# A change to a kernel

A Trainium2 kernel in raw Bass. Each change is traced through the code before it is run; then its result is given, and at the end why.

## The inputs

From the reference program:

~~~python
kernel_name = 'mk_conv_preact_d2_conv_nchw384_34d6cf'
~~~

The reference program's inputs, by name, type and shape:

~~~text
x: float32 [8, 384, 64, 64]
L0_conv_Wq: float32 [384, 384]
L0_conv_bq: float32 [384]
L0_conv_Wk: float32 [384, 384]
L0_conv_bk: float32 [384]
L0_conv_Wv: float32 [384, 384]
L0_conv_bv: float32 [384]
L0_conv_Wfc: float32 [384, 384]
L0_conv_bfc: float32 [384]
L1_conv_fft_filter: float32 [384, 8, 5]
L1_conv_w_in: float32 [384, 384]
L1_conv_w_dw: float32 [384, 1, 3, 3]
L1_conv_w_out: float32 [384, 192]
~~~

## The kernel

This version passes the check below. Parts that the changes do not touch are left out, as marked.

~~~python
import math
import numpy as np
import concourse.bass as bass
from concourse import mybir
from contextlib import ExitStack
B, C, H, W = 8, 384, 64, 64
NTOK = H * W
P = 128
KB = C // P
CHUNK = 512
NCH = NTOK // CHUNK
ROWS = CHUNK // W
TPC = CHUNK // P
NT = NCH * TPC
HEADS, HD = 6, 64
HALF = C // 2
ROT = HALF // 2
GROUP = C // 32
PATCH = 8
HP, WP = H + 2, W + 2
TAPS = 9
PE_TAPS, PE_BLOCKS = 1, 2
PE_LAST = (6, 6)
POOL_TAPS = 6
EARLY = [(1, 0), (2, 0), (1, 1), (3, 0), (2, 1), (4, 0), (3, 1), (5, 0), (4, 1), (5, 1)]
LATE = [(6, 2), (6, 0), (7, 2), (7, 0), (8, 2), (8, 0), (6, 1), (7, 1), (8, 1)]
NE = len(EARLY)
ND = NE + len(LATE)
LAST = [(6, 2), (6, 0), (7, 2), (7, 0), (8, 2), (8, 0), (6, 1), (7, 1), (8, 1)]
ND_IMAGE = (NCH - 1) * ND + len(LAST)
GN_EPS = 1e-5
NORM_EPS = 1e-6
THETA = 10000.0
GBLOCKS = [(k, m) for m in range(KB) for k in range(KB) if abs(k - m) <= 1]
# ... lines 35 to 42 left out
    def source_sin(ang):
        s = np.sin(ang)
        return np.concatenate([s[..., nf:], -s[..., :nf]], axis=-1)
# ... lines 46 to 96 left out
def build_program(nc, x, wqkv_t, bqk, bv, wfc_t, bfc, filt, w_in_t, w_dw, w_out_t,
                  cos_h, sin_h, cs_w, mats, gavg, rowpick, out, images=B):
    fp32, fp32r = mybir.dt.float32, mybir.dt.float32r
    ALU, ACT, AX = mybir.AluOpType, mybir.ActivationFunctionType, mybir.AxisListType
# ... lines 101 to 103 left out
    x1_dram = nc.dram_tensor("x1_scratch", (images, C, NTOK), fp32, kind="Internal").ap()
    x1_v = x1_dram.rearrange("b (k p) (c n) -> b p k c n", p=P, n=CHUNK)
    ctx = ExitStack()
    with ctx:
        def sb(name, shape, dt=fp32):
            return ctx.enter_context(nc.sbuf_tensor(name, shape, dt))
        def sem(name):
            return ctx.enter_context(nc.semaphore(name))
# ... lines 112 to 115 left out
        ident, headmask, phi, phi_t, sel = (t_mats[:, j, :] for j in range(5))
        t_gavg = sb("t_gavg", [P, len(GBLOCKS), P])
        t_rowpick = sb("t_rowpick", [P, 2])
        ones_r = sb("ones_r", [P, P], fp32r)
# ... lines 120 to 146 left out
        counted = sb("counted", [P, 32])
        ksum = sb("ksum", [P, KB])
        nrm = sb("nrm", [P, TPC * HEADS])
        big = sb("big", [P, KB * HP * WP])
        q_all = big[:, 0:NT * C].rearrange("p (t c) -> p t c", c=C)
        first_x = big[:, 0:KB * NTOK].rearrange("p (c k n) -> p c k n", c=NCH, k=KB)
        filt_img = big[:, :].rearrange("p (k y z) -> p k y z", k=KB, z=WP)
        xr = sb("xr", [P, 2, KB, CHUNK])
        def overlay(*variants):
            made = []
            for variant in variants[:-1]:
                with ExitStack() as inner:
                    made.append([inner.enter_context(nc.sbuf_tensor(n, s, d)) for n, s, d in variant])
            made.append([sb(n, s, d) for n, s, d in variants[-1]])
            return made
        (kbc, mout_hi, mout_lo, qt_hi), (x_hi, x_lo) = overlay(
            [("kbc", [P, C], fp32), ("mout_hi", [P, KB, C], fp32r), ("mout_lo", [P, KB, C], fp32r),
             ("qt_hi", [P, 2, KB, CHUNK], fp32r)],
            [("x_hi", [P, 2, KB, CHUNK], fp32r), ("x_lo", [P, 2, KB, CHUNK], fp32r)])
        (kvfix, kdiag, kv_t), (qt_lo, ), (xa, ) = overlay(
            [("kvfix", [P, KB, P], fp32), ("kdiag", [P, KB, P], fp32), ("kv_t", [P, KB, P], fp32)],
            [("qt_lo", [P, 2, KB, CHUNK], fp32r)],
            [("xa", [P, 2, KB, CHUNK], fp32)])
        (w_raw, ), (qn, proj), (t1, t2, kt), (tb, gb, prod, gel) = overlay(
            [("w_raw", [P, KB, 3 * C], fp32)],
            [("qn", [P, 2, TPC, C], fp32), ("proj", [P, CHUNK], fp32)],
            [("t1", [P, 2, 2, 2, HALF], fp32), ("t2", [P, 2, 2, 2, HALF], fp32), ("kt", [P, 2, C], fp32)],
            [("tb", [P, 2, C], fp32), ("gb", [P, 2, C], fp32), ("prod", [P, 4, CHUNK], fp32),
             ("gel", [P, 2, CHUNK], fp32)])
        wout_raw = w_raw[:, 2, C:3 * C].rearrange("p (a n) -> p a n", a=2)
        vt = sb("vt", [P, 2, KB, P + 1])
        bank = [ctx.enter_context(nc.psum_tensor(f"bank{j}", [P, 512], fp32)) for j in range(8)]
        KVB = 6
        ABANK = ((0, 1, 2), (3, 4, 7))
        DFTB, INVB, OUTB = 2, 3, 4
        ACCB = (6, 7, 5)
        s_init = sem("s_init")
        s_cst = sem("s_cst")
        s_tab = sem("s_tab")
        s_late = sem("s_late")
        s_first = [sem(f"s_first{c}") for c in range(NCH)]
        s_raw = sem("s_raw")
        s_filter = sem("s_filter")
        s_split = sem("s_split")
        s_link = sem("s_link")
        s_xa = [sem(f"s_xa{j}") for j in range(2)]
        s_xr = [sem(f"s_xr{j}") for j in range(2)]
        s_proj = sem("s_proj")
        s_sum = sem("s_sum")
        s_st = [sem(f"s_st{j}") for j in range(2)]
        s_stat = sem("s_stat")
        s_x1s = sem("s_x1s")
        s_nrm = sem("s_nrm")
        s_hi = sem("s_hi")
        s_lo = sem("s_lo")
        s_xfree = sem("s_xfree")
        s_qkv = sem("s_qkv")
        s_rope = sem("s_rope")
        s_add = sem("s_add")
        s_exp = sem("s_exp")
        s_elu = sem("s_elu")
        s_v = sem("s_v")
        s_kv = sem("s_kv")
        s_kd = sem("s_kd")
        s_kp = sem("s_kp")
        s_ka = sem("s_ka")
        s_prod = sem("s_prod")
        s_nd = sem("s_nd")
        s_qn = sem("s_qn")
        s_qnp = sem("s_qnp")
        s_mlo = sem("s_mlo")
        s_tp = sem("s_tp")
        s_qt = sem("s_qt")
        s_ql = sem("s_ql")
        s_out = sem("s_out")
        s_res = sem("s_res")
        s_gs = sem("s_gs")
        s_gp = sem("s_gp")
        s_ga = sem("s_ga")
        s_tm = sem("s_tm")
        s_t = sem("s_t")
        s_dft = sem("s_dft")
        s_f = sem("s_f")
# ... lines 230 to 236 left out
        s_gel = sem("s_gel")
        s_gate = sem("s_gate")
        s_rnd = sem("s_rnd")
        s_rest = sem("s_rest")
        s_past = sem("s_past")
        AHEAD = {s_lo: 6, s_xfree: 2, s_rope: 2, s_v: 2, s_kv: 2, s_tp: 6, s_ql: 2, s_qnp: 1, s_res: 6, s_t: 2,
                 s_dft: 2, s_f: 2, s_inv: 2, s_img: 2, s_x1s: 2, s_out: 6, s_elu: 2, s_qn: 1,
                 s_gate: 2, s_gel: 2, s_rest: 2, s_st[0]: 16, s_st[1]: 16}
        def steps(total, body):
            for c in range(total):
                body(c, c // 2, c, c % 2)
        def within(edge, a, b, off=0):
            return edge is None or a <= edge + off < b
        def chunk_of(view, i, c):
            return view[ds(i, 1), :, :, ds(c, 1), :].rearrange("b p k c n -> (b p) k (c n)")
        SPLIT = [(0, HALF, HD ** -0.5), (HALF, 2 * HALF, 1.0), (2 * HALF, 3 * HALF, HD ** -0.5),
                 (3 * HALF, 4 * HALF, 1.0), (4 * HALF, 6 * HALF, 1.0)]
        TG = 2
        NCST = 7
        def slot_of(q):
            return q if q < 4 else q - 3
        def by_patches(ap):
            return ap.rearrange("p (r w s) -> p w r s", r=ROWS, s=16)
        def out_bank(c, m):
            if c == NCH - 1:
                return (ACCB[2], ACCB[0])[m % 2]
            return INVB if c == NCH - 2 and m == 1 else OUTB
        def dw_count(i, c, step, last=False):
            return i * ND_IMAGE + c * ND + ((LAST if last else EARLY + LATE).index(step) + 1)
        block = ctx.enter_context(nc.Block())
        @block.sync
        def _(sp):
            def first_load(c):
                sp.dma_start(first_x[:, c], x_v[0, :, :, c, :]).then_inc(s_first[c], 16)
            sp.dma_start(w_raw[:, :, :], wqkv_t.rearrange("(k p) n -> p k n", p=P)).then_inc(s_raw, 16)
            for c in range(3):
                first_load(c)
            sp.wait_ge(s_split, 1)
            sp.dma_start(w_raw[:, 0, C:3 * C], bqk[0:1, :].to_broadcast([P, 2 * C])).then_inc(s_raw, 16)
            sp.dma_start(w_raw[:, :, 0:C], w_in_t.rearrange("(k p) n -> p k n", p=P)).then_inc(s_raw, 16)
            for dst, src in ((t_mats, mats), (t_gavg, gavg), (t_rowpick, rowpick), (bfc_c, bfc), (wdw, w_dw),
                             (wout_raw, w_out_t)):
# ... lines 279 to 283 left out
            for c in range(2):
                sp.dma_start(xa[:, c], x_v[0, :, :, c, :]).then_inc(s_xa[c], 16)
            for dst, src in ((t_csw, cs_w), (t_cosh, cos_h), (t_sinh, sin_h)):
                sp.dma_start(dst[:], src).then_inc(s_tab, 16)
            sp.dma_start(bv_bc[:], bv[0:1, :].to_broadcast([P, C])).then_inc(s_late, 16)
            sp.dma_start(wfc[:], wfc_t.rearrange("(k p) n -> p k n", p=P)).then_inc(s_late, 16)
            def wait(sem, value):
                sp.wait_ge(sem, value)
                sp.sem_inc(s_past, 1)
            for i in range(images):
                def load_next(c, h, par):
                    wait(s_stat, i * 8 + c + (NCH - 1))
                    wait(s_st[par], (i * 8 + 1) * 16)
                    sp.dma_start(xr[:, par], chunk_of(x_v, (i + 1) & (images - 1), c)).then_inc(s_xr[par], 16)
                load_next(0, 0, 0)
                load_next(1, 0, 1)
                def load_a(c, h, edge, par):
                    wait(s_lo, (i * 16 + c) * 3 + 9)
                    sp.dma_start(xa[:, par], chunk_of(x_v, i, c + 2)).then_inc(s_xa[par], 16)
                    load_next(c + 2, h + 1, par)
                steps(NCH - 2, load_a)
                def part_b(c, h, edge, par):
                    if within(edge, 0, NCH, -2):
                        wait(s_res, (i * 16 + c) * 3 + 3)
                        if c - 2 < NCH - 1:
                            wait(s_sum, i * (NCH - 1) + c - 1)
                        sp.dma_start(chunk_of(x1_v, i, c - 2), xr[:, par]).then_inc(s_st[par], 16)
                    if within(edge, 0, NCH):
                        wait(s_x1s, i * 8 + c + 1)
                        wait(s_st[par], (i * 8 + h + 1) * 16)
                        if edge in (0, 1):
                            wait(s_stat, i * 8 + c + (2 * NCH - 1))
                        sp.dma_start(xr[:, par], chunk_of(x_v, i, c)).then_inc(s_xr[par], 16)
                steps(NCH + 2, part_b)
                wait(s_x1s, i * 8 + (NCH + 2))
                def load_c(c, h, par):
                    wait(s_lo, (i * 16 + c + NCH) * 3 + 3)
                    wait(s_st[par], (i * 8 + h + 2) * 16)
                    sp.dma_start(xa[:, par], chunk_of(x1_v, i, c)).then_inc(s_xa[par], 16)
                for u in range(2):
                    wait(s_out, (i * 16 + (NCH - 1 + u)) * 3 + 6)
                    load_c(u, 0, u)
                def part_c(c, h, edge, par):
                    if within(edge, 0, NCH, 2):
                        load_c(c + 2, h + 1, par)
                    if edge in (NCH - 2, NCH - 1) and i + 1 < images:
                        wait(s_lo, (i * 16 + c + (NCH + 2)) * 3 + 3)
                        sp.dma_start(xa[:, par], chunk_of(x_v, i + 1, c - (NCH - 2)))\
                            .then_inc(s_xa[par], 16)
# ... lines 333 to 339 left out
            for par in range(2):
                wait(s_xa[par], images * 8 * 16)
                wait(s_st[par], (images * 8 + 1) * 16)
        @block.gpsimd
        def _(gp):
            nc.gpsimd.memset(fsel[:], 0.0)
            nc.gpsimd.memset(vt[:], 1.0)
            nc.gpsimd.memset(g_top[:].bitcast(fp32), 0.0)
            for j, (s, n) in enumerate(AHEAD.items()):
                nc.gpsimd.memset(counted[:, j:j + 1], 0.0).then_inc(s, n)
            nc.gpsimd.memset(counted[:, len(AHEAD):], 0.0).then_inc(s_init, 1)
            def low_part(m, k, par, patches=False):
                gp.wait_ge(s_hi, m * 3 + (k + 1))
                dst, src, hi = x_lo[:, par, k], xa[:, par, k], x_hi[:, par, k].bitcast(fp32)
                if patches:
                    dst, hi = (ap.rearrange("p (w r s) -> p w r s", r=ROWS, s=16) for ap in (dst, hi))
                    src = by_patches(src)
                nc.gpsimd.tensor_tensor(dst, src, hi, ALU.subtract).then_inc(s_lo, 1)
            def rotated_sum(T, p2):
                gp.wait_ge(s_rope, T + 3)
                a = t1[:, p2].rearrange("p b s (t f) -> p (b s) t f", t=2)
                b = t2[:, p2].rearrange("p b s (t f) -> p (b s) t f", t=2)
                nc.gpsimd.tensor_tensor(a, a, b[:, :, ::-1, :], ALU.add).then_inc(s_add, 1)
            for k in range(KB):
                low_part(0, k, 0)
            for i in range(images):
                rotated_sum(i * NT, 0)
                def part_a(c, h, edge, par):
                    T = (i * 8 + c) * 4
                    for j in range(TPC):
                        if j < KB and within(edge, 0, NCH, 1):
                            low_part(i * 16 + c + 1, j, 1 - par)
                        if j < TPC - 1 or within(edge, 0, NCH, 1):
                            rotated_sum(T + j + 1, (j + 1) % 2)
                steps(NCH, part_a)
                gp.wait_ge(s_ka, i * 5 + 1)
                gp.sem_inc(s_past, 1)
                def times_ksum(c, par):
                    n = i * 8 + c
                    gp.wait_ge(s_tp, n * 3 + 3)
                    nc.gpsimd.tensor_tensor(qn[:, par], q_all[:, ds(c * 4, 4), :],
                                            kbc[:, :].unsqueeze(1).to_broadcast([P, TPC, C]), ALU.mult)\
                        .then_inc(s_prod, 1)
                gp.wait_ge(s_tp, i * NCH * 3 + 3)
                nc.gpsimd.tensor_tensor(qn[:, 0, 0:TG], q_all[:, 0:TG, :],
                                        kbc[:, :].unsqueeze(1).to_broadcast([P, TG, C]), ALU.mult).then_inc(s_prod, 1)
                def part_b(c, h, edge, par):
                    n = i * 8 + c
                    gp.wait_ge(s_nd, n * 3 + 3)
                    gp.sem_inc(s_past, 1)
                    nc.gpsimd.tensor_tensor(qn[:, par, 0:TG].rearrange("p t (h d) -> p (t h) d", d=HD),
                                            q_all[:, ds(c * 4, TG), :].rearrange("p t (h d) -> p (t h) d", d=HD),
                                            nrm[:, 0:TG * HEADS].unsqueeze(2).to_broadcast([P, TG * HEADS, HD]), ALU.mult)\
                        .then_inc(s_qnp, 1)
                    if within(edge, 0, NCH, 1):
                        times_ksum(c + 1, 1 - par)
                    if c > 0:
                        gp.wait_ge(s_xr[1 - par], (i * 12 + 5 + (c - 1) // 2) * 16)
                        gp.wait_ge(s_proj, i * (NCH - 1) + c)
                        nc.gpsimd.tensor_tensor(xr[:, 1 - par, 2], xr[:, 1 - par, 2], proj[:, :], ALU.add).then_inc(s_sum, 1)
                steps(NCH, part_b)
                gp.wait_ge(s_qn, i * NCH + (NCH + 1))
                gp.sem_inc(s_past, 1)
                gp.wait_ge(s_qnp, i * NCH + (NCH + 1))
                gp.sem_inc(s_past, 1)
                nc.gpsimd.memset(filt_img[:, :, 0:HP:HP - 1, :], 0.0)
                nc.gpsimd.memset(filt_img[:, :, 1:HP - 1, 0:WP:WP - 1], 0.0).then_inc(s_brd, 1)
                gp.wait_ge(s_lo, (i * 16 + NCH + 1) * 3 + 6)
                gp.sem_inc(s_past, 1)
                def add_product(c, q):
                    n = i * 8 + c
                    gp.wait_ge(s_tap, n * POOL_TAPS + (q + 1))
                    if q > 1:
                        gp.wait_ge(s_padd, n * (POOL_TAPS - 1) + (q - 1))
                    nc.gpsimd.tensor_tensor(prod[:, 0], prod[:, 0], prod[:, slot_of(q)], ALU.add).then_inc(s_padd, 1)
                def gated_rest(c):
                    n = i * 8 + c
                    gp.wait_ge(s_rnd, n * 2 + 1)
                    nc.gpsimd.tensor_tensor(g_half[:, :], gel[:, 1], g_top[:, :].bitcast(fp32), ALU.subtract).then_inc(s_rest, 1)
                    gp.wait_ge(s_rnd, n * 2 + 2)
                    nc.gpsimd.tensor_tensor(g_lo[:, :], gel[:, 0], g_hi[:, :].bitcast(fp32), ALU.subtract).then_inc(s_rest, 1)
                def part_c(c, h, edge, par):
                    if within(edge, 0, NCH, -1):
                        for q in range(1, POOL_TAPS - 1):
                            add_product(c - 1, q)
                    if c >= 2:
                        gated_rest(c - 2)
                    if within(edge, 0, NCH, -1):
                        add_product(c - 1, POOL_TAPS - 1)
                    if within(edge, 0, NCH if i + 1 < images else NCH - 1):
                        for k in range(KB):
                            low_part(i * 16 + c + (NCH + 1), k, 1 - par, patches=(edge != NCH - 1))
                steps(NCH + 2, part_c)
        @block.scalar
        def _(act):
            act.wait_ge(s_init, 1)
            def normalise(loads, par):
                act.wait_ge(s_xa[par], loads * 16)
                for k in range(KB):
                    nc.scalar.activation(xa[:, par, k], xa[:, par, k], ACT.Identity, bias=shift[:, 1, k:k + 1],
                                         scale=rstd[:, 1, k:k + 1]).then_inc(s_nrm, 1)
            def high_part(m, par, patches=False):
                act.wait_ge(s_xfree, m + 1)
                for k in range(KB):
                    act.wait_ge(s_nrm, m * 3 + (k + 1))
                    dst, src = x_hi[:, par, k], xa[:, par, k]
                    if patches:
                        dst, src = dst.rearrange("p (w r s) -> p w r s", r=ROWS, s=16), by_patches(src)
                    nc.scalar.activation(dst, src, ACT.Copy).then_inc(s_hi, 1)
            def tile_a(T, p2):
                act.wait_ge(s_add, T + 1)
                nc.scalar.activation(t2[:, p2], t1[:, p2], ACT.Exp).then_inc(s_exp, 1)
                act.wait_ge(s_qkv, T * 3 + 3)
                act.wait_ge(s_kv, T + 1)
                nc.scalar.activation(vt[:, p2, :, 0:P], bank[ABANK[p2][2]][:, 0:C].rearrange("p (k n) -> p k n", k=KB),
                                     ACT.Copy).then_inc(s_v, 1)
                act.wait_ge(s_exp, T * 2 + 1)
                nc.scalar.activation(t1[:, p2], t1[:, p2], ACT.Relu).then_inc(s_exp, 1)
            def group_root(f):
                act.wait_ge(s_gs, f * 11 + 5)
                nc.scalar.activation(gstd[:, :, :], gvar[:, :, :], ACT.Sqrt).then_inc(s_ga, 1)
            group_root(0)
            high_part(0, 0)
            for i in range(images):
                tile_a(i * NT, 0)
                def part_a(c, h, edge, par):
                    T = (i * 8 + c) * 4
                    for j in range(TPC):
                        if j == 0 and within(edge, 0, NCH, 1):
                            high_part(i * 16 + c + 1, 1 - par)
                        if j < TPC - 1 or within(edge, 0, NCH, 1):
                            tile_a(T + j + 1, (j + 1) % 2)
                steps(NCH, part_a)
                act.wait_ge(s_kp, i * 5 + 1)
                nc.scalar.activation(kbc[:, :], bank[0][:, 0:C], ACT.Copy).then_inc(s_ka, 1)
                act.wait_ge(s_kp, i * 5 + 2)
                nc.scalar.activation(kv_t[:, :, :], bank[1][:, 0:C].rearrange("p (k n) -> p k n", k=KB), ACT.Copy)\
                    .then_inc(s_ka, 1)
                for j in range(KB):
                    act.wait_ge(s_kp, i * 5 + 3 + j)
                    nc.scalar.activation(mout_hi[:, j], bank[2 + j][:, 0:C], ACT.Copy).then_inc(s_ka, 1)
                def part_b(c, h, edge, par):
                    n = i * 8 + c
                    act.wait_ge(s_out, (i * 16 + c) * 3 + 3)
                    for j in range(KB):
                        if j == KB - 1 and c > 0:
                            act.wait_ge(s_out, (i * 16 + c) * 3 + 6)
                            act.wait_ge(s_sum, i * (NCH - 1) + (c - 1))
                            nc.scalar.activation(proj[:, :], bank[4 + 3 * (1 - par)][:, :], ACT.Identity,
                                                 bias=bfc_c[:, 2:3]).then_inc(s_proj, 1)
                        act.wait_ge(s_tp, n * 3 + (j + 7))
                        nc.scalar.activation(qt_hi[:, par, j], bank[(par + j) % 2][:, :], ACT.Copy).then_inc(s_qt, 1)
                steps(NCH, part_b)
                group_root(i + 1)
                def copy_t(T, p2):
                    act.wait_ge(s_tm, T + 1)
                    act.wait_ge(s_dft, T + 1)
                    nc.scalar.activation(tb[:, p2], bank[p2][:, 0:C], ACT.Copy).then_inc(s_t, 1)
                def copy_img(T, c, j):
                    act.wait_ge(s_inv, T + 3)
                    dst = filt_img[:, :, ds(c * ROWS + 1, ROWS), 1 + 16 * j:17 + 16 * j]
                    src = bank[INVB][:, 0:C].rearrange("p (k r s) -> p k r s", k=KB, s=16)
                    nc.scalar.activation(dst, src, ACT.Copy).then_inc(s_img, 1)
                def gelu(c, last):
                    n = i * 8 + c
                    act.wait_ge(s_rest, n * 2 + 2)
                    act.wait_ge(s_dw, dw_count(i, c, (8, 2), last))
                    nc.scalar.activation(gel[HD:P, 1], bank[ACCB[2]][0:HD, :], ACT.Gelu).then_inc(s_gel, 1)
                    act.wait_ge(s_dw, dw_count(i, c, (8, 0), last))
                    nc.scalar.activation(gel[:, 0], bank[ACCB[0]][:, :], ACT.Gelu).then_inc(s_gel, 1)
                def round_gated(c):
                    n = i * 8 + c
                    act.wait_ge(s_out, (i * 16 + c) * 3 + 3 * (NCH + 2))
                    act.wait_ge(s_gate, n * 2 + 3)
                    nc.scalar.activation(g_top[HD:P, :], gel[HD:P, 1], ACT.Copy)
                    nc.scalar.activation(gel[0:HD, 1].bitcast(fp32r), gel[HD:P, 1], ACT.Copy).then_inc(s_rnd, 1)
                    act.wait_ge(s_gate, n * 2 + 4)
                    nc.scalar.activation(g_hi[:, :], gel[:, 0], ACT.Copy).then_inc(s_rnd, 1)
                def product(c, q, first=False):
                    n = i * 8 + c
                    if q == 0:
                        act.wait_ge(s_img, n * 4 + 6)
                        if not first:
                            act.wait_ge(s_dw, dw_count(i, c - 1, (6, 2)))
                    if q != slot_of(q):
                        act.wait_ge(s_padd, n * (POOL_TAPS - 1) + slot_of(q))
                    nc.scalar.activation(prod[:, slot_of(q)].rearrange("p (r s) -> p r s", s=W),
                                         filt_img[:, 2, ds(c * ROWS + q // 3, ROWS), q % 3:q % 3 + W], ACT.Copy,
                                         scale=wdw[:, 2, q:q + 1]).then_inc(s_tap, 1)
# ... lines 529 to 533 left out
                def part_c(c, h, edge, par):
                    T = (i * 8 + c) * 4
# ... lines 536 to 570 left out
        def _(dve):
# ... lines 572 to 577 left out
            def link(ins):
                count[0] += 1
                ins.then_inc(s_link, 1)
                dve.wait_ge(s_link, count[0])
            def split(hi, lo, raw, scale):
                link(nc.vector.tensor_scalar(hi, raw, scale, None, ALU.mult))
                return nc.vector.scalar_tensor_tensor(lo, raw, scale, hi.bitcast(fp32), ALU.mult, ALU.subtract)
# ... lines 585 to 587 left out
            def first_stats(c):
                dve.wait_ge(s_first[c], 16)
                for k in range(KB):
                    ins = nc.vector.bn_stats(bn_x[:, k, c, :], first_x[:, c, k])
                ins.then_inc(s_stat, 1)
# ... lines 593 to 610 left out
                def nxt(ins, k):
                    ins.then_inc(s_gs, 1)
                    dve.wait_ge(s_gs, g + k)
# ... lines 614 to 636 left out
            def convolution_constants():
                for k in range(PE_BLOCKS):
                    for q in range(PE_LAST[k]):
                        nc.vector.tensor_scalar(tapdiag[:, sum(PE_LAST[:k]) + q], ident, wdw[:, k, q:q + 1], None, ALU.mult)
                dve.wait_ge(s_filter, 1)
                nc.vector.tensor_copy(fsel[:], bank[6][:, 0:C]).then_inc(s_split, 1)
            def normalise(s, loads, par):
                dve.wait_ge(s_xa[par], loads * 16)
                for k in range(KB):
                    nc.vector.tensor_scalar(xa[:, par, k], xa[:, par, k], gmean[:, s, k:k + 1],
                                            rstd[:, s, k:k + 1], ALU.subtract, ALU.mult).then_inc(s_nrm, 1)
            def rope(T, tile, p2):
                wide = [P, 2, ROT, 2]
                dve.wait_ge(s_elu, T + 1)
                tabs = [(t_cosh[:, ds(tile, 1), :].rearrange("p a f -> p (a f)"),
                         t_sinh[:, ds(tile, 1), :].rearrange("p a f -> p (a f)")),
                        (t_csw[:, 0, :], t_csw[:, 1, :])]
                for b in range(2):
                    dve.wait_ge(s_qkv, T * 3 + (b + 1))
                    src = bank[ABANK[p2][b]][:, 0:C].rearrange("p (s f r) -> p s f r", s=2, r=2)
                    for dst, tab in zip((t1, t2), tabs[b]):
                        ins = nc.vector.tensor_tensor(dst[:, p2, b].rearrange("p s (f r) -> p s f r", r=2), src,
                                                      tab.unsqueeze(1).unsqueeze(3).to_broadcast(wide), ALU.mult)
                ins.then_inc(s_rope, 1)
            def elu(T, tile, p2):
                dve.wait_ge(s_exp, T * 2 + 2)
                dve.wait_ge(s_kv, T + 1)
                qdst = q_all[:, ds(tile, 1), :].rearrange("p a (b f) -> p (a b) f", b=2)
                for s, dst in enumerate((qdst, kt[:, p2].rearrange("p (b f) -> p b f", b=2))):
                    ins = nc.vector.scalar_tensor_tensor(dst, t2[:, p2, :, s], 1.0, t1[:, p2, :, s], ALU.min, ALU.add)
                ins.then_inc(s_elu, 1)
            normalise(0, 1, 0)
            convolution_constants()
            dve.wait_ge(s_tab, 48)
            rope(0, 0, 0)
            for i in range(images):
                def part_a(c, h, edge, par):
                    T = (i * 8 + c) * 4
                    if within(edge, 0, NCH, 1):
                        normalise(0, i * 8 + 1 + h + par, 1 - par)
                    for j in range(TPC):
                        if j > 0:
                            if j == 1:
                                dve.wait_ge(s_xr[par], (i * 12 + 1 + h) * 16)
                            ins = nc.vector.bn_stats(bn_x[:, j - 1, ds(c, 1), :].rearrange("p c s -> p (c s)"), xr[:, par, j - 1])
                            if j == KB:
                                ins.then_inc(s_stat, 1)
                        if j < TPC - 1 or within(edge, 0, NCH, 1):
                            rope(T + j + 1, c * 4 + (j + 1), (j + 1) % 2)
                        elu(T + j, c * 4 + j, j % 2)
                steps(NCH, part_a)
                kvp = bank[KVB][:, 0:KB * (P + 1)].rearrange("p (k n) -> p k n", k=KB)
                dve.wait_ge(s_kv, i * NT + (NT + 2))
                nc.vector.tensor_copy(ksum[:, :], kvp[:, :, P]).then_inc(s_kd, 1)
                dve.wait_ge(s_lo, (i * 16 + NCH) * 3 + 6)
                dve.wait_ge(s_kd, i * 5 + 1)
                for j in range(KB):
                    ins = nc.vector.tensor_scalar(kdiag[:, j], ident, ksum[:, j:j + 1], None, ALU.mult)
                ins.then_inc(s_kd, 1)
                dve.wait_ge(s_late, 32)
                for j in range(KB):
                    ins = nc.vector.scalar_tensor_tensor(kvfix[:, j], bv_bc[:, j * P:(j + 1) * P], ksum[:, j:j + 1],
                                                         kvp[:, j, 0:P], ALU.mult, ALU.add)
                ins.then_inc(s_kd, 1)
                dve.wait_ge(s_kd, i * 5 + 3)
                nc.vector.tensor_tensor(kvfix[:, :, :], kvfix[:, :, :], headmask.unsqueeze(1).to_broadcast([P, KB, P]),
                                        ALU.mult).then_inc(s_kd, 1)
                def denominators(c, par):
                    n = i * 8 + c
                    by_head = qn[:, par].rearrange("p t (h d) -> p (t h) d", d=HD)
                    dve.wait_ge(s_prod, n + 1)
                    dve.wait_ge(s_qn, n + 1)
                    dve.wait_ge(s_qnp, n + 1)
                    nc.vector.tensor_reduce(nrm[:, :], by_head, AX.X, ALU.add).then_inc(s_nd, 1)
                    dve.wait_ge(s_nd, n * 3 + 1)
                    nc.vector.tensor_scalar(nrm[:, :], nrm[:, :], NORM_EPS, None, ALU.add).then_inc(s_nd, 1)
                    dve.wait_ge(s_nd, n * 3 + 2)
                    nc.vector.reciprocal(nrm[:, :], nrm[:, :]).then_inc(s_nd, 1)
                def divide_q(c, par):
                    n = i * 8 + c
                    by_head = qn[:, par].rearrange("p t (h d) -> p (t h) d", d=HD)
                    dve.wait_ge(s_nd, n * 3 + 3)
                    nc.vector.tensor_tensor(by_head[:, TG * HEADS:],
                                            q_all[:, ds(c * 4 + TG, TPC - TG), :].rearrange("p t (h d) -> p (t h) d", d=HD),
                                            nrm[:, TG * HEADS:].unsqueeze(2).to_broadcast([P, (TPC - TG) * HEADS, HD]),
                                            ALU.mult).then_inc(s_qn, 1)
                def low_q(c, par, blocks=range(KB)):
                    for j in blocks:
                        dve.wait_ge(s_qt, (i * 8 + c) * 3 + (j + 1))
                        nc.vector.tensor_tensor(qt_lo[:, par, j], bank[(par + j) % 2][:, :], qt_hi[:, par, j].bitcast(fp32),
                                                ALU.subtract).then_inc(s_ql, 1)
                def residual(r, loads, par, bias, blocks=(0, 1, 2)):
                    dve.wait_ge(s_xr[par], loads * 16)
                    for m in blocks:
                        dve.wait_ge(s_out, r * 3 + (m + 7))
                        ps = bank[2 + 3 * par + m if bias else out_bank(r - i * 16 - NCH, m)][:, :]
                        if bias:
                            ins = nc.vector.scalar_tensor_tensor(xr[:, par, m], ps, bfc_c[:, m:m + 1], xr[:, par, m],
                                                                 ALU.add, ALU.add)
                        else:
                            ins = nc.vector.tensor_tensor(xr[:, par, m], ps, xr[:, par, m], ALU.add)
                        ins.then_inc(s_res, KB - m if m == blocks[-1] and len(blocks) > 1 else 1)
                dve.wait_ge(s_ka, i * 5 + 1)
                dve.wait_ge(s_elu, i * NT + (NT + 2))
                nc.vector.tensor_tensor(qn[:, 0, TG:TPC], q_all[:, TG:TPC, :],
                                        kbc[:, :].unsqueeze(1).to_broadcast([P, TPC - TG, C]), ALU.mult).then_inc(s_kd, 1)
                dve.wait_ge(s_kd, i * 5 + 5)
                denominators(0, 0)
                divide_q(0, 0)
                for j in range(KB):
                    dve.wait_ge(s_ka, i * 5 + 3 + j)
                    nc.vector.tensor_tensor(mout_lo[:, j], bank[2 + j][:, 0:C], mout_hi[:, j].bitcast(fp32), ALU.subtract)\
                        .then_inc(s_mlo, 1)
                low_q(0, 0, (0, 1))
                def part_b(c, h, edge, par):
                    r, more = (i * 16 + c) * 3, c + 1 < NCH
                    if more:
                        denominators(c + 1, 1 - par)
                        divide_q(c + 1, 1 - par)
                    if c < NCH:
                        low_q(c, par, (2,))
                    if 1 <= c < NCH:
                        residual(i * 16 + c - 1, i * 12 + 4 + h + par, 1 - par, True, blocks=(0, 1))
                        for k in range(2):
                            dve.wait_ge(s_res, r + (4, 6)[k])
# ... lines 762 to 767 left out
                    if c == NCH:
                        for m in range(KB):
                            residual(i * 16 + c - 1, i * 12 + 4 + h + par, 1 - par, True, blocks=(m,))
                            dve.wait_ge(s_res, r + (m + 4))
                            ins = nc.vector.bn_stats(bn_x1[:, m, c - 1, :], xr[:, 1 - par, m])
# ... lines 773 to 775 left out
                def times_filter(T, p2):
                    dve.wait_ge(s_dft, T + 3)
                    dve.wait_ge(s_inv, T + 1)
                    nc.vector.tensor_tensor(gb[:, p2], bank[DFTB][:, 0:C], fsel[:, :], ALU.mult).then_inc(s_f, 1)
                ORDER = [(dy, dx) for dy in (-1, 0, 1) for dx in (-1, 0, 1)]
                def tap(c, q, k, last=False):
                    n = i * 8 + c
                    dy, dx = ORDER[q]
# ... lines 784 to 797 left out
                def gate_narrow(c, last):
                    n = i * 8 + c
                    dve.wait_ge(s_dw, dw_count(i, c, (8, 2), last))
                    dve.wait_ge(s_gel, n * 2 + 3)
                    nc.vector.tensor_tensor(gel[HD:P, 1], gel[HD:P, 1], bank[ACCB[2]][HD:P, :], ALU.mult).then_inc(s_gate, 1)
                def gate_wide(c, last):
                    n = i * 8 + c
                    dve.wait_ge(s_dw, dw_count(i, c, (8, 1), last))
                    dve.wait_ge(s_gel, n * 2 + 4)
                    nc.vector.tensor_tensor(gel[:, 0], gel[:, 0], bank[ACCB[1]][:, :], ALU.mult).then_inc(s_gate, 1)
                normalise(1, i * 8 + 5, 0)
                for k in range(KB):
                    dve.wait_ge(s_hi, (i * 16 + NCH) * 3 + (k + 1))
                    nc.vector.tensor_tensor(x_lo[:, 0, k].rearrange("p (w r s) -> p w r s", r=ROWS, s=16), by_patches(xa[:, 0, k]),
                                            x_hi[:, 0, k].bitcast(fp32).rearrange("p (w r s) -> p w r s", r=ROWS, s=16),
                                            ALU.subtract).then_inc(s_lo, 1)
                normalise(1, i * 8 + 5, 1)
                dve.wait_ge(s_brd, i + 1)
                def part_c(c, h, edge, par):
                    T = (i * 8 + c) * 4
# ... lines 818 to 820 left out
                    def add_out(d, m):
                        residual(i * 16 + c + (NCH - d), i * 12 + (8 if d == 2 else 7) + h + (0 if d == 2 else par),
                                 (par + d) % 2, False, (m,))
# ... lines 824 to 885 left out
        def _(pe):
            pe.wait_ge(s_init, 1)
            pe.wait_ge(s_cst, NCST * 16)
            nc.tensor.matmul(bank[6][:, 0:C], sel, fsel[:, :], start=True, stop=True).then_inc(s_filter, 1)
            def keep_warm(n, free):
                for _ in range(n):
                    nc.tensor.matmul(bank[free][:, :], win_hi[:, 0, 0:P], w_hi[:, 0, 0:CHUNK], start=True, stop=True)
            def group_avg(f, n_warm=0, free=0):
                for step, (wait, src) in enumerate(((1, lambda k: mv[:, :, k, 0]), (4, lambda k: dev[:, :, k]))):
                    if step == 1:
                        keep_warm(n_warm, free)
                    pe.wait_ge(s_gs, f * 11 + wait)
                    for m in range(KB):
                        ks = [k for k, mm in GBLOCKS if mm == m]
                        for k in ks:
                            ins = nc.tensor.matmul(bank[7][:, 2 * m:2 * m + 2], t_gavg[:, GBLOCKS.index((k, m)), :], src(k),
                                                   start=(k == ks[0]), stop=(k == ks[-1]))
                    ins.then_inc(s_gp, 1)
            group_avg(0)
            pe.wait_ge(s_split, 2)
            def split_product(dst, hi, lo, whi, wlo, m=None, first=True):
                for k in range(KB):
                    if m is not None:
                        pe.wait_ge(s_hi, m * 3 + (k + 1))
                    nc.tensor.matmul(dst, hi(k), whi(k), start=first and k == 0, stop=False)
                    nc.tensor.matmul(dst, hi(k), wlo(k), start=False, stop=False)
                for k in range(KB):
                    if m is not None:
                        pe.wait_ge(s_lo, m * 3 + (k + 7))
                    ins = nc.tensor.matmul(dst, lo(k), whi(k), start=False, stop=(k == KB - 1))
                return ins
            def project(T, m, par, j, blocks=range(3)):
                p2 = j % 2
                pe.wait_ge(s_rope, T + 1)
                pe.wait_ge(s_v, T + 1)
                tok = slice(j * P, (j + 1) * P)
                for b in blocks:
                    dst = bank[ABANK[p2][b]][:, 0:C]
                    cols = slice(b * C, (b + 1) * C)
                    if b < 2:
                        nc.tensor.matmul(dst, ones_r[:, :], qkbias[:, cols], start=True, stop=False)
                    ins = split_product(dst, lambda k: x_hi[:, par, k, tok], lambda k: x_lo[:, par, k, tok],
                                        lambda k: w_hi[:, k, cols], lambda k: w_lo[:, k, cols],
                                        m if j == 0 and b == 0 else None, first=(b == 2))
                    ins.then_inc(s_qkv, 1)
            def add_kv(T, j, first=False, last=False, frees=False):
                pe.wait_ge(s_elu, T + 3)
                pe.wait_ge(s_v, T + 3)
                p2 = j % 2
                for k in range(KB):
                    ins = nc.tensor.matmul(bank[KVB][:, k * (P + 1):(k + 1) * (P + 1)], kt[:, p2, k * P:(k + 1) * P],
                                           vt[:, p2, k, :], start=(first and k == 0), stop=last, skip_group_check=True)
                    if frees and k == 0:
                        ins.then_inc(s_xfree, 1)
                ins.then_inc(s_kv, 1)
            for j in range(2):
                project(j, 0, 0, j)
            for i in range(images):
                def part_a(c, h, edge, par):
                    T = (i * 8 + c) * 4
                    first = edge == 0
                    m = i * 16 + c
                    project(T + 2, m, par, 2)
                    if first:
                        pe.wait_ge(s_res, i * 48 + 6)
                    add_kv(T, 0, first=first)
                    project(T + 3, m, par, 3)
                    add_kv(T + 1, 1, frees=True)
                    if within(edge, 0, NCH, 1):
                        project(T + 4, m + 1, 1 - par, 0)
                    if edge == NCH - 1:
                        keep_warm(4, 5)
                    add_kv(T + 2, 2)
                    if within(edge, 0, NCH, 1):
                        project(T + 5, m + 1, 1 - par, 1)
                    if edge == NCH - 1:
                        keep_warm(6, 5)
                    add_kv(T + 3, 3, last=(edge == NCH - 1))
                steps(NCH, part_a)
                keep_warm(4, 5)
                pe.wait_ge(s_kd, i * 5 + 2)
                nc.tensor.matmul(bank[0][:, 0:C], ones_r[:, :].bitcast(fp32), kdiag[:, :, :], start=True, stop=True).then_inc(s_kp, 1)
                keep_warm(2, 5)
                pe.wait_ge(s_kd, i * 5 + 4)
                for j in range(KB):
                    ins = nc.tensor.transpose(bank[1][:, j * P:(j + 1) * P], kvfix[:, j], ident)
                ins.then_inc(s_kp, 1)
                pe.wait_ge(s_ka, i * 5 + 2)
                pe.wait_ge(s_late, 32)
                for j in range(KB):
                    nc.tensor.matmul(bank[2 + j][:, 0:C], kv_t[:, j], wfc[:, j], start=True, stop=True).then_inc(s_kp, 1)
                def transpose_q(c, par, blocks=range(KB)):
                    n = i * 8 + c
                    pe.wait_ge(s_qn, n + 2)
                    pe.wait_ge(s_qnp, n + 2)
                    for j in blocks:
                        pe.wait_ge(s_ql, n * 3 + (j + 1))
                        for u in range(TPC):
                            ins = nc.tensor.transpose(bank[(par + j) % 2][:, u * P:(u + 1) * P],
                                                      qn[:, par, u, j * P:(j + 1) * P], ident)
                        ins.then_inc(s_tp, 1)
                keep_warm(10, 5)
                transpose_q(0, 0)
                pe.wait_ge(s_ka, i * 5 + 5)
                pe.wait_ge(s_mlo, i * 3 + 3)
                pe.sem_inc(s_past, 1)
                def out_high(c, par, m):
                    r, n = (i * 16 + c) * 3, i * 8 + c
                    if m < 2 or c < 2:
                        pe.wait_ge(s_res, r + ((1, 3, 3)[m] if c >= 2 else m + 1))
                    else:
                        pe.wait_ge(s_proj, i * (NCH - 1) + (c - 1))
                    for j in range(KB):
                        if m == 0:
                            pe.wait_ge(s_qt, n * 3 + (j + 1))
                        for w in (mout_hi, mout_lo):
                            nc.tensor.matmul(bank[2 + 3 * par + m][:, :], w[:, j, m * P:(m + 1) * P], qt_hi[:, par, j],
                                             start=(j == 0 and w is mout_hi), stop=False)
                def out_low(c, par, m):
                    for j in range(KB):
                        if m == 0:
                            pe.wait_ge(s_ql, (i * 8 + c) * 3 + (j + 3))
                        ins = nc.tensor.matmul(bank[2 + 3 * par + m][:, :], mout_hi[:, j, m * P:(m + 1) * P], qt_lo[:, par, j],
                                               start=False, stop=(j == KB - 1))
                    ins.then_inc(s_out, 1)
                def part_b(c, h, edge, par):
                    more = c + 1 < NCH
                    out_high(c, par, 0)
                    out_high(c, par, 1)
                    out_low(c, par, 0)
                    out_low(c, par, 1)
                    if more:
                        transpose_q(c + 1, 1 - par, (0, 1))
                    out_high(c, par, 2)
                    out_low(c, par, 2)
                    if more:
                        transpose_q(c + 1, 1 - par, (2,))
# ... lines 1023 to 1028 left out
                def t_tile(T, m, par, j):
                    p2 = j % 2
                    pe.wait_ge(s_t, T + 1)
                    pix = slice(j * P, (j + 1) * P)
                    split_product(bank[p2][:, 0:C], lambda k: x_hi[:, par, k, pix], lambda k: x_lo[:, par, k, pix],
                                  lambda k: win_hi[:, k], lambda k: win_lo[:, k], m if j == 0 else None).then_inc(s_tm, 1)
                def dft_tile(T, j):
                    p2 = j % 2
                    pe.wait_ge(s_t, T + 3)
                    pe.wait_ge(s_f, T + 2)
                    nc.tensor.matmul(bank[DFTB][:, 0:C], phi, tb[:, p2], start=True, stop=True).then_inc(s_dft, 1)
                def inverse_tile(T, j, frees=False):
                    p2 = j % 2
                    pe.wait_ge(s_f, T + 3)
                    pe.wait_ge(s_img, T + 2)
                    for k in range(KB):
                        ins = nc.tensor.matmul(bank[INVB][:, k * P:(k + 1) * P], gb[:, p2, k * P:(k + 1) * P], phi_t,
                                               start=True, stop=True)
                        if frees and k == 0:
                            ins.then_inc(s_xfree, 1)
                    ins.then_inc(s_inv, 1)
                def out_block(c, m):
                    pe.wait_ge(s_rest, (i * 8 + c) * 2 + 4)
                    pe.wait_ge(s_res, (i * 16 + c + NCH) * 3 + (m + 6 if c < NCH - 2 else 5 + max(m, 1)))
                    dst = bank[out_bank(c, m)][:, :]
                    cols = slice(m * P, (m + 1) * P)
                    nc.tensor.matmul(dst, wout_hi[:, 0, cols], g_hi[:, :], start=True, stop=False)
                    nc.tensor.matmul(dst, wout_lo[:, 0, cols], g_hi[:, :], start=False, stop=False)
                    nc.tensor.matmul(dst, wout_hi[:, 0, cols], g_lo[:, :], start=False, stop=False)
                    nc.tensor.matmul(dst, wout_hi[:, 1, cols], g_half[:, :], start=False, stop=False)
                    nc.tensor.matmul(dst, wout_lo[:, 1, cols], g_half[:, :], start=False, stop=True).then_inc(s_out, 1)
                def taps(c, k, n_taps=PE_TAPS):
                    n = i * 8 + c
                    pe.wait_ge(s_img, n * 4 + 6)
                    if k == 0:
                        pe.wait_ge(s_gel, n * 2 + 2)
                    else:
                        pe.wait_ge(s_gate, n * 2 + 2)
                    for q in range(n_taps):
                        ins = nc.tensor.matmul(bank[ACCB[k]][:, :], tapdiag[:, sum(PE_LAST[:k]) + q],
                                               filt_img[:, k, ds(c * ROWS + q // 3, ROWS), q % 3:q % 3 + W],
                                               start=(q == 0), stop=(q == n_taps - 1))
                    ins.then_inc(s_ptap, 1)
                def part_c(c, h, edge, par):
                    T = (i * 8 + c) * 4
# ... lines 1074 to 1077 left out
                    if edge == NCH:
                        pe.wait_ge(s_img, (i + 1) * NT + 2)
                        pe.wait_ge(s_f, (i + 1) * NT + 2)
                        pe.wait_ge(s_t, (i + 1) * NT + 2)
                        if i + 1 < images:
                            project((i + 1) * NT, (i + 1) * 16, 0, 0)
# ... lines 1084 to 1120 left out
def kernel(x, L0_conv_Wq, L0_conv_bq, L0_conv_Wk, L0_conv_bk, L0_conv_Wv, L0_conv_bv, L0_conv_Wfc, L0_conv_bfc,
# ... lines 1122 to 1147 left out
    aps = {k: nc.dram_tensor(k, v.shape, mybir.dt.from_np(v.dtype), kind="ExternalInput").ap() for k, v in arrays.items()}
    out = nc.dram_tensor("out", (images, C, NTOK), mybir.dt.float32, kind="ExternalOutput").ap()
# ... lines 1150 to 1153 left out
~~~

## The check

Each version is built for the chip and then run in the instruction-level simulator with its race detector on. The run must end, and the outputs must be finite and agree with the reference within bounds. A version can fail by a data race, a semaphore race, a deadlock, NaN or inf, wrong values, a read of memory that it has not written, or a refusal by the build. The simulator fills memory that was never written with NaN and refuses most reads of bytes that still belong to an earlier tile.

## Change 1, to the kernel above

~~~diff
--- before.py
+++ after.py
@@ -163,14 +163,15 @@
             [("kbc", [P, C], fp32), ("mout_hi", [P, KB, C], fp32r), ("mout_lo", [P, KB, C], fp32r),
              ("qt_hi", [P, 2, KB, CHUNK], fp32r)],
             [("x_hi", [P, 2, KB, CHUNK], fp32r), ("x_lo", [P, 2, KB, CHUNK], fp32r)])
-        (kvfix, kdiag, kv_t), (qt_lo, ), (xa, ) = overlay(
-            [("kvfix", [P, KB, P], fp32), ("kdiag", [P, KB, P], fp32), ("kv_t", [P, KB, P], fp32)],
+        (kvfix, kv_t), (qt_lo, ), (xa, ) = overlay(
+            [("kvfix", [P, KB, P], fp32), ("kv_t", [P, KB, P], fp32)],
             [("qt_lo", [P, 2, KB, CHUNK], fp32r)],
             [("xa", [P, 2, KB, CHUNK], fp32)])
-        (w_raw, ), (qn, proj), (t1, t2, kt), (tb, gb, prod, gel) = overlay(
+        (w_raw, ), (qn, proj), (t1, t2, kt, kacc), (tb, gb, prod, gel) = overlay(
             [("w_raw", [P, KB, 3 * C], fp32)],
             [("qn", [P, 2, TPC, C], fp32), ("proj", [P, CHUNK], fp32)],
-            [("t1", [P, 2, 2, 2, HALF], fp32), ("t2", [P, 2, 2, 2, HALF], fp32), ("kt", [P, 2, C], fp32)],
+            [("t1", [P, 2, 2, 2, HALF], fp32), ("t2", [P, 2, 2, 2, HALF], fp32), ("kt", [P, 2, C], fp32),
+             ("kacc", [P, C], fp32)],
             [("tb", [P, 2, C], fp32), ("gb", [P, 2, C], fp32), ("prod", [P, 4, CHUNK], fp32),
              ("gel", [P, 2, CHUNK], fp32)])
         wout_raw = w_raw[:, 2, C:3 * C].rearrange("p (a n) -> p a n", a=2)
@@ -208,6 +209,7 @@
         s_v = sem("s_v")
         s_kv = sem("s_kv")
         s_kd = sem("s_kd")
+        s_kacc = sem("s_kacc")
         s_kp = sem("s_kp")
         s_ka = sem("s_ka")
         s_prod = sem("s_prod")
@@ -252,6 +254,7 @@
         SPLIT = [(0, HALF, HD ** -0.5), (HALF, 2 * HALF, 1.0), (2 * HALF, 3 * HALF, HD ** -0.5),
                  (3 * HALF, 4 * HALF, 1.0), (4 * HALF, 6 * HALF, 1.0)]
         TG = 2
+        KADDS = NT - 2
         NCST = 7
         def slot_of(q):
             return q if q < 4 else q - 3
@@ -360,6 +363,11 @@
                 a = t1[:, p2].rearrange("p b s (t f) -> p (b s) t f", t=2)
                 b = t2[:, p2].rearrange("p b s (t f) -> p (b s) t f", t=2)
                 nc.gpsimd.tensor_tensor(a, a, b[:, :, ::-1, :], ALU.add).then_inc(s_add, 1)
+            def add_keys(i, t):
+                gp.wait_ge(s_elu, i * NT + t + 3)
+                if t > 1:
+                    gp.wait_ge(s_kacc, i * KADDS + t - 1)
+                nc.gpsimd.tensor_tensor(kacc[:, :], kt[:, 0] if t == 1 else kacc[:, :], kt[:, t % 2], ALU.add).then_inc(s_kacc, 1)
             for k in range(KB):
                 low_part(0, k, 0)
             for i in range(images):
@@ -371,6 +379,8 @@
                             low_part(i * 16 + c + 1, j, 1 - par)
                         if j < TPC - 1 or within(edge, 0, NCH, 1):
                             rotated_sum(T + j + 1, (j + 1) % 2)
+                        if 1 <= c * TPC + j <= KADDS:
+                            add_keys(i, c * TPC + j)
                 steps(NCH, part_a)
                 gp.wait_ge(s_ka, i * 5 + 1)
                 gp.sem_inc(s_past, 1)
@@ -661,6 +671,8 @@
             def elu(T, tile, p2):
                 dve.wait_ge(s_exp, T * 2 + 2)
                 dve.wait_ge(s_kv, T + 1)
+                if T % NT >= 2:
+                    dve.wait_ge(s_kacc, T // NT * KADDS + max(T % NT - 2, 1))
                 qdst = q_all[:, ds(tile, 1), :].rearrange("p a (b f) -> p (a b) f", b=2)
                 for s, dst in enumerate((qdst, kt[:, p2].rearrange("p (b f) -> p b f", b=2))):
                     ins = nc.vector.scalar_tensor_tensor(dst, t2[:, p2, :, s], 1.0, t1[:, p2, :, s], ALU.min, ALU.add)
@@ -685,20 +697,20 @@
                             rope(T + j + 1, c * 4 + (j + 1), (j + 1) % 2)
                         elu(T + j, c * 4 + j, j % 2)
                 steps(NCH, part_a)
+                dve.wait_ge(s_lo, (i * 16 + NCH) * 3 + 6)
+                dve.wait_ge(s_kp, i * 5 + 1)
+                nc.vector.tensor_tensor(qn[:, 0, TG:TPC], q_all[:, TG:TPC, :],
+                                        bank[0][:, 0:C].unsqueeze(1).to_broadcast([P, TPC - TG, C]), ALU.mult).then_inc(s_kd, 1)
                 kvp = bank[KVB][:, 0:KB * (P + 1)].rearrange("p (k n) -> p k n", k=KB)
                 dve.wait_ge(s_kv, i * NT + (NT + 2))
-                nc.vector.tensor_copy(ksum[:, :], kvp[:, :, P]).then_inc(s_kd, 1)
-                dve.wait_ge(s_lo, (i * 16 + NCH) * 3 + 6)
-                dve.wait_ge(s_kd, i * 5 + 1)
-                for j in range(KB):
-                    ins = nc.vector.tensor_scalar(kdiag[:, j], ident, ksum[:, j:j + 1], None, ALU.mult)
-                ins.then_inc(s_kd, 1)
+                nc.vector.tensor_copy(ksum[:, :], kvp[:, :, P]).then_inc(s_kd, 2)
                 dve.wait_ge(s_late, 32)
+                dve.wait_ge(s_kd, i * 5 + 3)
                 for j in range(KB):
                     ins = nc.vector.scalar_tensor_tensor(kvfix[:, j], bv_bc[:, j * P:(j + 1) * P], ksum[:, j:j + 1],
                                                          kvp[:, j, 0:P], ALU.mult, ALU.add)
                 ins.then_inc(s_kd, 1)
-                dve.wait_ge(s_kd, i * 5 + 3)
+                dve.wait_ge(s_kd, i * 5 + 4)
                 nc.vector.tensor_tensor(kvfix[:, :, :], kvfix[:, :, :], headmask.unsqueeze(1).to_broadcast([P, KB, P]),
                                         ALU.mult).then_inc(s_kd, 1)
                 def denominators(c, par):
@@ -736,10 +748,6 @@
                         else:
                             ins = nc.vector.tensor_tensor(xr[:, par, m], ps, xr[:, par, m], ALU.add)
                         ins.then_inc(s_res, KB - m if m == blocks[-1] and len(blocks) > 1 else 1)
-                dve.wait_ge(s_ka, i * 5 + 1)
-                dve.wait_ge(s_elu, i * NT + (NT + 2))
-                nc.vector.tensor_tensor(qn[:, 0, TG:TPC], q_all[:, TG:TPC, :],
-                                        kbc[:, :].unsqueeze(1).to_broadcast([P, TPC - TG, C]), ALU.mult).then_inc(s_kd, 1)
                 dve.wait_ge(s_kd, i * 5 + 5)
                 denominators(0, 0)
                 divide_q(0, 0)
@@ -960,13 +968,16 @@
                         project(T + 5, m + 1, 1 - par, 1)
                     if edge == NCH - 1:
                         keep_warm(6, 5)
+                    if edge == NCH - 1:
+                        pe.wait_ge(s_kacc, (i + 1) * KADDS)
+                        nc.tensor.matmul(bank[0][:, 0:C], ones_r[:, :].bitcast(fp32), kacc[:, :], start=True, stop=False)
+                        pe.wait_ge(s_elu, T + 6)
+                        nc.tensor.matmul(bank[0][:, 0:C], ones_r[:, :].bitcast(fp32), kt[:, 1], start=False, stop=True)\
+                            .then_inc(s_kp, 1)
                     add_kv(T + 3, 3, last=(edge == NCH - 1))
                 steps(NCH, part_a)
-                keep_warm(4, 5)
-                pe.wait_ge(s_kd, i * 5 + 2)
-                nc.tensor.matmul(bank[0][:, 0:C], ones_r[:, :].bitcast(fp32), kdiag[:, :, :], start=True, stop=True).then_inc(s_kp, 1)
-                keep_warm(2, 5)
-                pe.wait_ge(s_kd, i * 5 + 4)
+                keep_warm(6, 5)
+                pe.wait_ge(s_kd, i * 5 + 5)
                 for j in range(KB):
                     ins = nc.tensor.transpose(bank[1][:, j * P:(j + 1) * P], kvfix[:, j], ident)
                 ins.then_inc(s_kp, 1)
~~~

### Trace

1. The diff, in order.
- The second overlay drops `kdiag`, so `kv_t` moves from float 768 to float 384 of the `xa`/`qt_lo` region.
- The third overlay adds `kacc` [P, 384] after `kt`.
- New semaphore `s_kacc`; new constant `KADDS` = 30.
- GpSimd: `add_keys` for tiles 1 to 30 of each image, reading `kt`, writing `kacc`.
- VectorE `elu`: an extra wait on `s_kacc`.
- VectorE after part_a: the `qn[:, 0, TG:TPC]` product moves to the front and reads `bank[0]`; the `kdiag` product is gone; `s_kd` is renumbered.
- The old `qn` product goes, with its waits on `s_ka` and `s_elu`.
- TensorE: two matmuls into `bank[0]` before the last `add_kv`, replacing the `kdiag` matmul; the transposes now wait for `s_kd` 5.

2. Space. The third overlay's third variant is 1536 + 1536 + 768 + 384 = 4224 floats. The last variant is 768 + 768 + 2048 + 1024 = 4608 and is the one kept, so the region does not grow. The second overlay is still bounded by `xa`, 3072 floats.

3. What lies under `kacc`? It covers floats 3840 to 4224. `w_raw` ends at 3456 and `proj` at 3584. `gel` starts at 3584, so `kacc` lies over the end of `gel[:, 0]` and the start of `gel[:, 1]`. Can part_c write `gel` before TensorE has read `kacc`? ScalarE writes `gel` after its own `act.wait_ge(s_kp, i * 5 + 1)`, which the second matmul increments; TensorE matmuls finish in order. The other direction: `kacc` of image i+1 is first written behind a wait on `s_elu`, and that `elu` follows VectorE's residuals, which wait on `s_out`. `out_block` waits on `s_rest`, so the reads of `gel` are finished. Part of VectorE's part_c is left out, but `kt` already overlaps `gel[:, 0]` from 3584 and hangs on the same chain.

4. The sum. t=1 writes `kt[:, 0]` + `kt[:, 1]`, tiles 0 and 1. t=2 adds `kt[:, 0]`, tile 2. t=16 adds tile 16 and t=30 tile 30. In part_a the index `c * TPC + j` reaches 30 at c=7, j=2; index 31 is skipped. TensorE adds tile 31 from `kt[:, 1]` with `start=False`. All 32 tiles enter once, and `ones_r` as the stationary operand broadcasts the column sums to every partition. This is what ones times `kdiag` gave, in the same column order.

5. Are the `add_keys` waits right? `s_elu` starts at 2 through `AHEAD`. For t=1 in image 0 the wait is 4, meaning tiles 0 and 1 are done. For t=30 it is 33, tiles 0 to 30. The running sum is guarded by `gp.wait_ge(s_kacc, i * KADDS + t - 1)`: 1 at t=2, 29 at t=30.

6. Can `elu` overwrite `kt` too early? Tile 2 waits for `s_kacc` 1, and t=1 read tile 0. Tile 3 waits for 1, and t=1 read tile 1 too. Tile 4 waits for 2, tile 31 for 29. Tiles 0 and 1 of the next image have no such wait, but VectorE has passed `dve.wait_ge(s_kp, i * 5 + 1)`, which follows both new matmuls and their wait for all 30 additions.

7. Does the new loop of waits close on itself? At step t GpSimd issues `rotated_sum(t+1)` and then `add_keys(t)`, which waits for `elu(t)`. `elu(t)` needs exp and relu of t, from a sum issued one step earlier, and additions up to t-2 (for tile 2, addition 1). `rotated_sum(t+1)` needs rope t+1, which VectorE issues before `elu(t)`. At a chunk edge, project T+4 needs the lows of the next chunk, issued at j=0 to 2. They sit behind `add_keys` of T-1, T and T+1 at most, which need `elu` up to T+1. `elu(T+3)` wants `s_kv` T+4, which with 2 in advance is kv through T+1; TensorE issues that before project T+4. No cycle.

8. `bank[0]` as the new target. Its last user is project of tile 30, read by rope 30. TensorE waits for `s_kacc` (i+1)*30; the last addition waits for `elu` 30, which VectorE issues after rope 30. The second matmul waits for `s_elu` T+6 = 34, all 32 tiles. No other matmul touches `bank[0]` between start and stop; `add_kv` uses bank 6.

9. `s_kp` now rises before the last `add_kv`. ScalarE then writes `kbc`, which lies over `x_hi[:, 0, 0]`. Par 0's last chunk is 6; its projections precede the new matmuls and its lows precede project 28. GpSimd's `qn[:, 0, 0:TG]` and VectorE's `qn[:, 0, TG:TPC]` lie over `t1`, whose readers ended with `elu` 31, behind `s_elu` 34. The removed `s_elu` and `s_ka` waits are covered through `s_kp`.

10. `s_kd`: the `qn` product gives 1, `ksum` adds 2 to reach 3, `kvfix` 4, the mask 5. The wait for 3 needs both earlier instructions, so `ksum` has landed. The total stays 5 per image. `s_kp` stays 1 + 1 + 3.

11. The moved `kv_t`, floats 384 to 768. ScalarE writes it after `s_kp` 2, behind `s_kd` 5 and the `s_lo` wait, so every low of `xa` is over. `low_q(0, 0, (0, 1))` overwrites it after waiting for `s_ka` up to 5, which follows all three matmuls that read `kv_t`.

12. The `qn` product takes one tensor from PSUM (`bank[0]`, broadcast) and one from SBUF, which is legal on VectorE. But ScalarE's `kbc` copy reads the same `bank[0]` behind the same `s_kp` value. Does anything order the two? No: VectorE no longer waits for `s_ka` here. On the Trainium skill's PSUM page, two engines on one bank and quadrant collide, reads against reads included, so on silicon this pair is a hazard. Neither access writes the bank, so there is no conflicting value by ordinary data-race rules. The printed lines do not settle whether the detector counts two reads as a bank conflict.

13. Next write to `bank[0]`: `transpose_q(0, 0)` waits for `s_qn` and `s_qnp` n+2. The first follows the VectorE product, the second follows GpSimd's wait on `s_ka`. Both reads are over by then.

14. Weighing. The sums, counts, overlays and queue orders close. The riskiest new access is VectorE's read of `bank[0]`; its data is closed by `dve.wait_ge(s_kp, i * 5 + 1)`, while its overlap with ScalarE's read stays open. If the version fails, a PSUM bank conflict there would be first. The likelier forecast is that two reads are accepted and the outputs agree.

Verdict before the run: it passes the check (chance of passing: 66 in 100).

### Result

The version failed with a data race.

~~~text
PsumBankConflict: PSUM bank conflict (core 0): Activation READ(bank0) and the earlier DVE READ(bank0) both use PSUM bank 0, partitions 0-31, and nothing orders them: the earlier instruction is DVE instruction #329 and engine Activation is only synchronized with DVE instructions through #328.
Prior Instruction I-12521 : DVE TensorTensor wait:S[s_kp]>=1 out=[dt.float32@qn_set+768:[[3072, 128], [1, 768]]] in=[dt.float32@big_set+768:[[13068, 128], [1, 768]], dt.float32@bank0_set:[[512, 128], [0, 2], [1, 384]]] op=AluOpType.mult  update:S[s_kd]++1
Current Instruction I-5980 : ACT Activation wait:S[s_kp]>=1 out=[dt.float32@kbc_set:[[384, 128], [1, 384]]] in=[dt.float32@bank0_set:[[512, 128], [1, 384]], 0, 1, 0] func=ActivationFunctionType.Copy  update:S[s_ka]++1
~~~

## Trying a fix

Step 12 left this pair open, and the conflict check refused it: ACT's `kbc` copy I-5980 and DVE's `qn` product I-12521 (DVE #329) both wait only for `s_kp` 1 and read bank 0. Making ScalarE wait for the product's `s_kd` increment orders them and keeps the early read.

~~~diff
--- before.py
+++ after.py
@@ -482,4 +482,5 @@
                 steps(NCH, part_a)
                 act.wait_ge(s_kp, i * 5 + 1)
+                act.wait_ge(s_kd, i * 5 + 1)
                 nc.scalar.activation(kbc[:, :], bank[0][:, 0:C], ACT.Copy).then_inc(s_ka, 1)
                 act.wait_ge(s_kp, i * 5 + 2)
~~~

The first `s_kd` increment of each image belongs to the product, so the copy now starts after that read. The product needs only `s_lo` and `s_kp`, neither of which needs `kbc`, so no cycle appears; the `ksum` increment follows on the same in-order engine. No count changes. `mout_lo` and `low_q` already wait for ScalarE's copies of their banks. The risk is a later fault that this stop hid, likely around `kacc` or the moved `kv_t`. Chance of passing: 87 in 100.

The patched version passed the check.

The run confirms that one wait on `s_kd` orders the two bank 0 reads and that no second fault shows; the patched version was not run on a chip. It cures the fault and keeps VectorE's PSUM read, giving up the overlap of the two reads: `kbc`, and GpSimd's product from it, now come after VectorE's. "both wait only for `s_kp` 1" is false: VectorE first passes its `s_lo` wait.

## Why change 1 failed

The deciding rule is the Trainium skill's PSUM page: two different engines on one bank and 32-partition quadrant at the same time collide, reads against reads included. Unordered, the pair would harm a chip whenever the reads overlap; the page measures ScalarE-read with VectorE-read raising `PSUM_COLLISION`, mostly with wrong data. Before the change VectorE read `kbc` in SBUF behind `dve.wait_ge(s_ka, i * 5 + 1)`, and ScalarE alone read the bank then.

The trace in hindsight. Step 12 found the pair and the rule, then left the matter open with "The printed lines do not settle whether the detector counts two reads as a bank conflict". That is true of the check's text, but the page cited in the same step says that reads against reads collide, and that was the rule to forecast by. Step 14 forecast that two reads are accepted, against the rule in hand.

Step 9 is false where it says "The removed `s_elu` and `s_ka` waits are covered through `s_kp`". That holds for `s_elu` but not for `s_ka`: `s_kp` says that the matmuls are done; it says nothing of ScalarE's copy, which `s_ka` reports. Having listed the removed wait, the step should have asked which engine's work it waited for and whether that engine shares the new operand's bank.

Step 3 has a loose end: `kacc` covers the last 256 floats of `gel[:, 0]` and the first 128 of `gel[:, 1]`, and the closing of the VectorE side leans on lines left out. The patched version passed, so no fault showed there.

To carry over. When an engine's operand moves from an SBUF copy to the PSUM bank that another engine copies from, check that one of the two reads is ordered after the other's completion, by a direct wait or a chain of waits; a shared wait on the matmul alone leaves two reads of one bank and quadrant unordered, which is a conflict.
